# A change to a kernel

A Trainium2 kernel in raw Bass. Each change is traced through the code before it is run; then its result is given, and at the end why.

## The inputs

From the reference program:

~~~python
kernel_name = 'mk_early_fusion_embed_d2_tok_img768_r4_f64e65'
~~~

The reference program's inputs, by name, type and shape:

~~~text
x: float32 [8, 2, 128, 128]
x_txt: int32 [8, 128]
mask_BS_i2_0: int32 [8, 128]
L0_tok_proj_w: float32 [192, 512]
L0_tok_proj_b: float32 [192]
L0_tok_pos_emb: float32 [1, 64, 192]
L0_txt_token_table: float32 [8000, 192]
L0_txt_segm_table: float32 [3, 192]
L0_attn_W_biv: float32 [192, 192]
L0_attn_b_biv: float32 [192]
L0_attn_W_decay: float32 [1, 192]
L0_attn_b_decay: float32 [1]
L0_attn_W_in: float32 [192, 192]
L0_attn_b_in: float32 [192]
L0_ffn_router_w: float32 [192, 8]
L0_ffn_router_b: float32 [8]
L0_ffn_w1: float32 [8, 192, 288]
L0_ffn_b1: float32 [8, 288]
L0_ffn_w2: float32 [8, 288, 192]
L0_ffn_b2: float32 [8, 192]
L1_attn_qkv_w: float32 [576, 192]
L1_attn_proj_w: float32 [192, 192]
L1_attn_proj_b: float32 [192]
L1_ffn_ln_gamma: float32 [192]
L1_ffn_ln_beta: float32 [192]
L1_ffn_router_w: float32 [192, 8]
L1_ffn_w1: float32 [8, 192, 768]
L1_ffn_w2: float32 [8, 768, 192]
~~~

## The kernel

This version passes the check below. Parts that the changes do not touch are left out, as marked.

~~~python
from contextlib import ExitStack
import numpy as np
import concourse.bass as bass
from concourse import mybir
F32 = mybir.dt.float32
BF16 = mybir.dt.bfloat16
I32 = mybir.dt.int32
U32 = mybir.dt.uint32
ALU = mybir.AluOpType
ACT = mybir.ActivationFunctionType
AX = mybir.AxisListType.X
P = 128
B, NPATCH, NTXT, D = 8, 64, 128, 192
T = NPATCH + NTXT
NTOK = B * T
# ... lines 16 to 18 left out
NK = D // KC
# ... lines 20 to 22 left out
NCH = 4
NE = 8
TOPK = 2
NA = TOPK * NJ
# ... lines 27 to 33 stand in the diff
TCH = 64
NCHUNK = T // TCH
PBLK = (8,) * 7
PAIRS = sum(PBLK)
PAIR0 = T - 2 * PAIRS
RING = 4
NV = 2
C1 = 3.140625
C2 = np.pi - C1
MAGIC = 1.5 * 2.0 ** 23
C_ID, C_TRI, C_ONE, C_IOTA, C_MASK = 0, P, 2 * P, 3 * P, 4 * P
# ... lines 45 to 56 left out
def build(nc, x, out):
    ctx = ExitStack()
    with ctx:
        def sb(name, shape, dt=F32):
            return ctx.enter_context(nc.sbuf_tensor(name, shape, dt))
        def sem(name):
            return ctx.enter_context(nc.semaphore(name))
        class Chain:
            def __init__(self, eng, s):
                self.eng, self.sem, self.n = eng, s, 0
            def __call__(self, ins):
# ... lines 68 to 74 stand in the diff
        ident = con[:, C_ID:C_ID + P]
        iota = con[:, C_IOTA:C_IOTA + P]
        sinpos = sb("sinpos", [P, D])
        bp = sb("bp", [P, 2, D])
        h = sb("h", [P, NJ, D])
        xn = sb("xn", [P, NJ, D])
# ... lines 81 to 98 left out
        sd2 = sb("sd2", [P, 2, NJ])
        rs2 = sb("rs2", [P, 2, NJ])
        nm2 = sb("nm2", [P, 2, NJ])
# ... lines 102 to 108 stand in the diff
        ix = sb("ix", [P, NJ, 8], U32)
        ex = sb("ex", [P, NJ, NE + 2])
        idxf = sb("idxf", [P, NJ, 2])
# ... lines 112 to 114 left out
        gate2 = sb("gate2", [P, NJ, TOPK])
# ... lines 116 to 127 left out
        gs = sb("gs", [P, 32])
# ... lines 129 to 131 left out
        xTs = sb("xTs", [P, 2, NK, P])
# ... lines 133 to 135 left out
        def carve(reg, n):
            nonlocal o
            o += n
            return reg[:, o - n:o]
        mraw = carve(reg1, T * NCH * 12)
        Mt = mraw.rearrange("p (t a r c) -> p t a r c", a=NCH, r=3, c=4)
        Mf = mraw.rearrange("p (t a e) -> p e a t", a=NCH, e=12)
        hist = carve(reg1, (T + 1) * NCH * 4).rearrange("p (t a c) -> p t a c", a=NCH, c=4)
        biv = carve(reg1, 3 * NCH * T).rearrange("p (c a t) -> p c a t", c=3, a=NCH)
        dec = carve(reg1, NCH * T).rearrange("p (a t) -> p a t", a=NCH)
        U = NCH * TCH
        def unit(v, n):
            return v.rearrange("p (c a t) -> p c a t", c=n, a=NCH)
        class Buffers:
            def __init__(self, front, back):
                at = 0
                def take(v, n):
                    nonlocal at
                    at += n * U
                    return unit(v[:, at - n * U:at], n)
# ... lines 156 to 160 left out
        prod = carve(reg1, NCH * 12)
        negI = carve(reg1, P)
        LW = P + 2 * NE
        idw = carve(reg1, 3 * LW).rearrange("p (c w) -> p c w", c=3)
        basew = carve(reg1, NCH * 3 * 2 * NE).rearrange("p (t c w) -> p t c w", t=NCH, c=3)
        ODD = (0, 8, 24, 41)
        NODD = ODD[-1]
        podd = carve(reg1, 17 * 48).rearrange("p (i a r c) -> p i a r c", a=NCH, r=3, c=4)
# ... lines 169 to 175 stand in the diff
            return v[:, first * 48:(first + n) * 48].rearrange("p (i a r c) -> p i a r c", a=NCH, r=3, c=4)
        term = [[of_pairs(reg3, (3 * b + k) * PBLK[0], PBLK[0]) for k in range(3)] for b in range(2)]
        comp = [of_pairs(a1f, sum(PBLK[:b]), n) for b, n in enumerate(PBLK[:6])]
# ... lines 179 to 181 left out
        assert o <= NR1
        o = 0
        w1b = carve(reg1, NE * W1R).rearrange("p (e f) -> p e f", e=NE)
        w2b = carve(reg1, NE * (HID1 // HC1) * D).rearrange("p (e c n) -> p e c n", e=NE, n=D)
        o = 0
        patchT = carve(reg1, 4 * PD).rearrange("p (k t) -> p k t", k=4)
        projT = carve(reg1, 4 * D).rearrange("p (k n) -> p k n", k=4)
        lab = carve(reg1, B * NTXT)[0:NSEG, :].bitcast(I32)
        lab2 = carve(reg1, B * NTXT)[0:NSEG, :].bitcast(I32)
        lab3 = carve(reg1, B * NTXT)[0:NSEG, :].bitcast(I32)
        ohl = carve(reg1, B * NTXT)[0:NSEG, :]
        zero = a1[:, 0, :]
        o = NE * W1R + NE * (HID1 // HC1) * D
        xT3 = carve(reg1, NJ * D).rearrange("p (q n) -> p q n", n=3 * P)
        qkvw = carve(reg1, 3 * WQ).rearrange("p (v n) -> p v n", v=3)
        prn = carve(reg1, NK * D)[0:KC, :].rearrange("p (k n) -> p k n", k=NK)
        assert o <= NR1
        w1r = xT[:, :, :].rearrange("p k t -> p (k t)")[:, 0:2 * W1R].rearrange("p (b f) -> p b f", b=2)
        NR2 = NE * NK * HID0 + NE * (HID0 // HC0) * D
        reg2 = sb("reg2", [P, NR2])
        o = 0
        w1a = carve(reg2, NE * NK * HID0)[0:KC + 1, :].rearrange("p (e k f) -> p e k f", e=NE, k=NK)
        w2a = carve(reg2, NE * (HID0 // HC0) * D)[0:KC + 1, :].rearrange("p (e c n) -> p e c n", e=NE, n=D)
        o = 0
        qT = carve(reg2, NK * NTOK)[0:KC, :].rearrange("p (g t) -> p g t", g=NK)
        kb = carve(reg2, NJ * D).rearrange("p (j n) -> p j n", j=NJ)
        vb = carve(reg2, NJ * NK * KV).rearrange("p (j n) -> p j n", n=KV)
# ... lines 209 to 214 stand in the diff
            "p (a v q) -> p a v q", a=NA, v=NV)
        attT = reg3[0:KC + 1, 0:NK * NTOK].rearrange("p (g t) -> p g t", g=NK)
        att = a1
        o = 0
        hact = carve(reg3, HID1)
        hTs = carve(reg3, HID1)
# ... lines 221 to 227 stand in the diff
        ld_ffn0 = sem("ld_ffn0"); ld_attn = sem("ld_attn"); ld_ffn1 = sem("ld_ffn1"); ld_rt = sem("ld_rt")
        zero_ready = sem("zero_ready"); zero_done = sem("zero_done");
        ids_ready = sem("ids_ready"); ohl_ready = sem("ohl_ready")
# ... lines 231 to 250 left out
        xd_written = sem("xd_written")
# ... lines 252 to 254 left out
        slot_ready = sem("slot_ready"); oneP_ready = sem("oneP_ready"); oneS_ready = sem("oneS_ready")
        inv_mm = sem("inv_mm")
        route_done = sem("route_done"); idx2_ready = sem("idx2_ready")
        xs_ready = [sem(f"xs_ready{s}") for s in range(RING)]
        scat = [sem(f"scat{s}") for s in range(RING)]
        tx_mm = sem("tx_mm"); tx_ev = sem("tx_ev"); g1_mm = sem("g1_mm"); act_done = sem("act_done")
        w1r_act = sem("w1r_act"); w1r_dve = sem("w1r_dve")
        th_mm = sem("th_mm"); th_ev = sem("th_ev"); g2_mm = sem("g2_mm"); y_ev = sem("y_ev")
        acc_ld = [sem(f"acc_ld{g}") for g in range(4)]
        att_ones = sem("att_ones"); base1_ready = sem("base1_ready"); pr_read = sem("pr_read")
        kv_mm = sem("kv_mm"); k_ev = sem("k_ev"); v_ev = sem("v_ev"); q_mm = sem("q_mm"); q_ev = sem("q_ev")
        bb_ready = sem("bb_ready"); bias_mm = sem("bias_mm"); rwg_ready = sem("rwg_ready")
        st_mm = sem("st_mm"); st_ev = sem("st_ev"); nd_mm = sem("nd_mm"); att_ready = sem("att_ready")
# ... lines 268 to 270 left out
        block = ctx.enter_context(nc.Block())
        NPAIR = NJ // 2
        NBP = B // 2
        SLOTS = 32
        NGRP = T // SLOTS
        ring = [bank[2 + b][:, :].rearrange("p (t a c) -> p t a c", a=NCH, c=4) for b in range(2)]
        def slot(i):
# ... lines 278 to 283 stand in the diff
        UB = [2, 3, 4, 5, 6, 7, 0, 1, 4, 5, 6, 7]
        RECIP_AT = 18
        XT_BASE = {1: 0, 2: NPAIR, 3: NPAIR + 2}
# ... lines 287 to 296 left out
        def ln_cols(n, g):
            if n == 3:
                return slice(*ACC[g])
            if n == 2:
                return slice(GROUPS[2][g][0], GROUPS[2][g][-1] + 1)
            m = len(GROUPS[n][0])
            return slice(m * g, m * g + m)
        def tok_rows(dram, first=0):
            return dram[first:first + NTOK, :].rearrange("(j p) n -> p j n", p=P)
# ... lines 306 to 325 left out
        def turns_of(act, link, c):
            S = sets[c]
            act.wait_ge(th_ready, c + 1)
            link(nc.scalar.activation(S.yy[:, 0], S.th[:, 1], ACT.Identity, bias=con[:, C_MAGIC:C_MAGIC + 1],
                                      scale=float(1.0 / np.pi)))
            link(nc.scalar.activation(S.yy[:, 0], S.yy[:, 0], ACT.Identity, bias=con[:, C_MAGIC + 1:C_MAGIC + 2]))
            nc.scalar.activation(S.nn[:, 0], S.yy[:, 0], ACT.Copy, scale=-C1)
            nc.scalar.activation(S.nn[:, 1], S.yy[:, 0], ACT.Copy, scale=-C2).then_inc(turns_ready, 1)
        def trig_of(act, link, c):
# ... lines 335 to 338 left out
            nc.scalar.activation(S.trig[:, 2], S.trig[:, 1], ACT.Sin, bias=con[:, C_HPI:C_HPI + 1],
# ... lines 340 to 345 left out
        def turns(l, i):
            return l * sum(1 for n in range(NT) if n % RING == i % RING) + i // RING
        def wait_scatters(eng, l):
            for s in range(RING):
                eng.wait_ge(scat[s], 16 * (sum(1 for i in range(NT) if i % RING == s) * (l + 1)))
        def load_acc(eng, p):
            wait_scatters(eng, 0)
            buf = (xn, a1)[p]
            rows = tok_rows(ybuf, p * NTOK)
            for g, ab in enumerate(ACC):
                js = slice(*ab)
                eng.dma_start(buf[:, js, :], rows[:, js, :]).then_inc(acc_ld[g], 16)
        @block.sync
        def _(sp):
            sp.dma_start(projT, x["projT"].rearrange("(k p) n -> p k n", p=P)).then_inc(ld_patch, 16)
            for q in range(2):
                ts = slice(q * PD // 2, (q + 1) * PD // 2)
                sp.dma_start(patchT[:, :, ts], x["patchT"].rearrange("(k p) t -> p k t", p=P)[:, :, ts]
                             ).then_inc(ld_half[q], 16)
            sp.dma_start(con[:, :], x["consts"]).then_inc(ld_con, 16)
# ... lines 366 to 368 left out
            for k in range(NK):
                rows = slice(k * KC, (k + 1) * KC)
# ... lines 371 to 376 left out
            sp.dma_start(gb2[:, :, :], x["gb2"]).then_inc(ld_rt, 16)
# ... lines 378 to 380 left out
            sp.dma_start(xd[0][NTOK:ROWS, :], zero).then_inc(zero_done, 16)
            sp.dma_start(xd[1][NTOK:ROWS, 0:D], zero).then_inc(zero_done, 16)
            sp.dma_start(xd[1][NTOK:ROWS, D:D2], zero[:, 0:D2 - D]).then_inc(zero_done, 16)
# ... lines 384 to 389 left out
            for g in range(3):
                js = slice(4 * g, 4 * g + 4)
                sp.wait_ge(xn_ready, NJ + 4 * g + 4)
                sp.dma_start(tok_rows(xd[0])[:, js, :], xn[:, js, :]).then_inc(xd_written, 16)
            sp.dma_start(qkvw[:, 0, :], x["qkvT"][0:P, :]).then_inc(ld_attn, 16)
            sp.dma_start(qkvw[:, 1, :], x["qkvT"][D - P:D, :]).then_inc(ld_attn, 16)
            sp.dma_start(qkvw[0:64, 2, :], x["qkvT"][P:D, :]).then_inc(ld_attn, 16)
            sp.dma_start(qkvw[64:P, 2, :], x["qkvT"][0:64, :]).then_inc(ld_attn, 16)
# ... lines 398 to 413 stand in the diff
            wait_scatters(sp, 1)
        @block.gpsimd
        def _(pool):
# ... lines 417 to 421 left out
            for b in range(B):
                pool.indirect_dma_start(xn[:, NPJ + b, :], None, x["table"],
                                        bass.IndirectOffsetOnAxis(ap=ids2[:, b:b + 1], axis=0)
# ... lines 425 to 491 left out
            def expert_dma(l):
                def gather(i):
                    if i >= RING:
                        pool.wait_ge(tx_ev if l else tx_mm, l * NT + i - RING + 1)
                    pool.indirect_dma_start(xs[:, i % RING, 0:(D, D2)[l]], None, xd[l],
                                            bass.IndirectOffsetOnAxis(ap=idxs[:, i:i + 1], axis=0)
                                            ).then_inc(xs_ready[i % RING], 16)
                def scatter(i):
                    pool.wait_ge(y_ev, l * NT + i + 1)
                    if l == 0:
                        pool.indirect_dma_start(ybuf, bass.IndirectOffsetOnAxis(ap=idx2[:, i:i + 1], axis=0),
                                                ys[:, i % RING, :], None).then_inc(scat[i % RING], 16)
                        return
                    if i:
                        pool.wait_ge(scat[(i - 1) % RING], 16 * (turns(l, i - 1) + 1))
                    pool.indirect_dma_start(out, bass.IndirectOffsetOnAxis(ap=idxs[:, i:i + 1], axis=0),
                                            ys[:, i % RING, :], None, compute_op=ALU.add).then_inc(scat[i % RING], 16)
                pool.wait_ge(xd_written, 16 * (3, 6)[l])
# ... lines 510 to 539 left out
        def _(act):
# ... lines 541 to 550 left out
            def ln_std(n, g):
# ... lines 552 to 557 left out
                nc.scalar.activation(sd2[:, 0, js] if n == 4 else std[:, js], mv[:, js, 1], ACT.Sqrt,
                                     bias=con[:, C_EPS:C_EPS + 1]).then_inc(std_ready, 1)
# ... lines 560 to 600 left out
            def bivectors(g):
                for cc in range(3):
                    u = 4 * g + cc
                    act.wait_ge(proj_mm, u + 1)
                    nc.scalar.activation(biv[64:P, cc, :, NPATCH:T],
                                         bank[UB[u]][0:64, :].rearrange("p (a t) -> p a t", a=NCH),
                                         ACT.Copy).then_inc(ev_biv, 1)
            def xt_evac(q):
                act.wait_ge(xt_psum, q + 1)
                col = 256 * (q % NPAIR)
                nc.scalar.activation(xT[0:KC, :, col:col + 256],
                                     bank[q % 2][0:KC, :].rearrange("p (k t) -> p k t", k=NK),
                                     ACT.Copy).then_inc(xT_ready, 1)
# ... lines 614 to 619 left out
            nc.scalar.activation(negI, ident, ACT.Copy, scale=-1.0).then_inc(neg_ready, 1)
# ... lines 621 to 626 left out
            nc.scalar.activation(setA.rd[:, 0], chunk(dec, 0), ACT.Copy, scale=2.0).then_inc(rd_ready, 1)
# ... lines 628 to 651 left out
            nc.scalar.activation(rsum[:, :, :], bank[0][:, n:n + 2 * NE].rearrange("p (v e) -> p v e", v=2),
                                 ACT.Copy).then_inc(rsum_ready, 1)
# ... lines 654 to 659 left out
            def keep_diagonal(c):
# ... lines 661 to 663 left out
                nc.scalar.activation(entries(c, slice(10, 11)),
                                     bank[7][:, 0:U].rearrange("p (e a t) -> p e a t", e=1, a=NCH),
                                     ACT.Copy).then_inc(diag_ev, 1)
            def keep_off(c):
                for r, (bk, sl) in enumerate(((5, slice(1, 5, 3)), (6, slice(6, 10, 3)), (4, slice(2, 9, 6)))):
                    act.wait_ge(asm_mm, 4 * (c - 1) + 2 + r)
                    nc.scalar.activation(entries(c, sl), bank[bk][:, :].rearrange("p (e a t) -> p e a t", e=2, a=NCH),
                                         ACT.Copy).then_inc(off_ev, 1)
# ... lines 672 to 674 left out
            def keep_states(g):
                end = SLOTS * (g + 1)
                read = 2 * (end if end <= PAIR0 else PAIR0 + (end - PAIR0) // 2) + (1 if g + 1 < NGRP else 0)
                for half in range(2):
                    act.wait_ge(scan_self[half], read)
                if g + 1 < NGRP:
                    nc.scalar.activation(hist[:, SLOTS * g + 1:end + 1], ring[g % 2], ACT.Copy).then_inc(hist_copied, 1)
                else:
                    act.wait_ge(odd_mult, 1)
                    nc.scalar.activation(hist[:, SLOTS * g + 2:end + 1:2], ring[g % 2][:, 1:SLOTS:2],
                                         ACT.Copy).then_inc(hist_copied, 1)
            def keep_pairs(b):
                act.wait_ge(pair_mm, b + 1)
                nc.scalar.activation(comp[b].rearrange("p i a r c -> p (i a r c)"), bank[PAIR_BANK[b]][:, 0:48 * PBLK[b]],
                                     ACT.Copy).then_inc(pair_ready, 1)
# ... lines 690 to 716 left out
            def route_share(l):
                act.wait_ge(slot_ready, l + 1)
                for half in range(2):
                    a0, a1_ = half * NAACT // 2, (half + 1) * NAACT // 2
# ... lines 721 to 724 left out
                    nc.scalar.activation(oneA[:, a0:a1_, :], oneA[:, a0:a1_, :], ACT.Relu,
                                         bias=con[:, C_ONE:C_ONE + 1], scale=-1.0).then_inc(oneS_ready, 1)
            def experts(l, func, hid):
                def nonlin(i, p):
                    act.wait_ge(g1_mm, l * NT + i + 1)
                    if hid == HID0:
                        nc.scalar.activation(hact[:, 0:hid], bank[2][:, 0:hid], func).then_inc(act_done, 1)
                    else:
                        half = hid // 2
                        nc.scalar.activation(hT2[:, p, 0:half], bank[2 + 2 * p][:, 0:half], func)
                        nc.scalar.activation(hT2[:, p, half:hid], bank[3 + 2 * p][:, 0:half],
                                             func).then_inc(act_done, 1)
                def copy_w(i, p):
                    e = act.value_load(et[0:1, i:i + 1], min_val=0, max_val=NE - 1)
                    nc.scalar.activation(w1r[:, p, W1R // 2:W1R],
                                         w1b.rearrange("p e f -> p (e f)")[:, bass.ds(e * W1R + W1R // 2, W1R // 2)],
                                         ACT.Copy).then_inc(w1r_act, 1)
                nc.scalar.activation(scr[:, :], con[:, C_ONE:C_ONE + 1], func)
                act.wait_ge(route_done, l + 1)
                if l:
                    act.wait_ge(ld_ffn1, 16 * 4 * NE)
                    copy_w(0, 0)
                    copy_w(1, 1)
                nonlin(0, 0)
                for i in range(NT):
                    if l and i + 2 < NT:
                        copy_w(i + 2, i % 2)
                    if i + 1 < NT:
                        nonlin(i + 1, (i + 1) % 2)
            for ch in range(NCH):
                act.wait_ge(back_mm, 3 + ch)
                nc.scalar.activation(h[:, NPJ + ch:NPJ + ch + 5:4, :].rearrange("p a (n c) -> p a c n", c=3),
                                     bank[TB[ch]][:, 0:3 * LW].rearrange("p (c w) -> p c w", c=3)[:, :, 0:P].rearrange(
                                         "p c (a n) -> p a c n", a=2), ACT.Copy).then_inc(h_added, 1)
            ln_std(2, 1)
# ... lines 760 to 765 left out
            def xt3_evac(q):
                act.wait_ge(xt_psum, XT_BASE[3] + q + 1)
                nc.scalar.activation(xT3[:, q, :], bank[q % 2][:, 0:3 * P], ACT.Copy).then_inc(xT_ready, 1)
            def v_evac(g):
                act.wait_ge(kv_mm, 2 * g + 2)
                for a in range(2):
                    ps = bank[4 + a][:, 0:2 * DL].rearrange("p (j n) -> p j n", j=2)
                    c = slice(3 * a, 3 * a + 7, 6) if g == 0 else slice(6 * g - 5 + a, 6 * g - 1 + a, 3)
                    nc.scalar.activation(lgx[:, c, :], ps[:, :, D:DL], ACT.Copy).then_inc(l3_ev, 1)
                    nc.scalar.activation(vb4[:, 4 * g + a:4 * g + 4:2, :, 0:KC],
                                         ps[:, :, 0:D].rearrange("p j (a n) -> p j a n", a=NK),
                                         ACT.Copy).then_inc(v_ev, 1)
# ... lines 778 to 788 left out
            def att_evac(i):
                act.wait_ge(at_mm, i + 1)
                t = NPJ + 2 * i
                nc.scalar.activation(attT[0:KC, :, t * P:(t + 2) * P],
                                     bank[5][0:KC, :].rearrange("p (g t) -> p g t", g=NK), ACT.Copy).then_inc(at_ev, 1)
                nc.scalar.activation(attT[0:KC, :, i * P:(i + 1) * P],
                                     bank[6][0:KC, 0:2 * P].rearrange("p (g t) -> p g t", g=NK),
                                     ACT.Copy).then_inc(at_ev, 1)
# ... lines 797 to 810 left out
            nc.scalar.activation(h[:, i, :], b0[:, 0:D], ACT.Copy)
            link(nc.scalar.activation(h[:, t:t + 2, :], b1[:, 0:2 * DL].rearrange("p (j n) -> p j n", j=2)[:, :, 0:D],
                                      ACT.Copy))
# ... lines 814 to 817 left out
            experts(1, ACT.Silu, HID1)
        @block.vector
        def _(dve):
# ... lines 821 to 823 left out
            V.memset(xTs[KC:KC + 1, :, 1, :], 1.0).then_inc(ones_ready, 1)
# ... lines 825 to 833 left out
            V.tensor_scalar(ohl, lab2, con[0:NSEG, C_PART:C_PART + 1], None, ALU.is_equal).then_inc(ohl_ready, 1)
# ... lines 835 to 941 left out
            def product(t, entries, s, half):
                ch = slice(2 * half, 2 * half + 2)
                if s:
                    dve.wait_ge(scan_self[half], 2 * s)
                V.tensor_tensor(prodv[:, ch], entries[:, ch], slot(t)[:, ch].unsqueeze(2).to_broadcast([P, 2, 3, 4]),
                                ALU.mult).then_inc(scan_self[half], 1)
            def total(t, s, half):
                ch = slice(2 * half, 2 * half + 2)
                dve.wait_ge(scan_self[half], 2 * s + 1)
                V.tensor_reduce(slot(t)[:, ch, 0:3], prodv[:, ch], AX, ALU.add).then_inc(scan_self[half], 1)
# ... lines 952 to 991 left out
            for half in range(2):
                dve.wait_ge(scan_self[half], 2 * (PAIR0 + PAIRS) - 2)
# ... lines 994 to 999 left out
            V.tensor_reduce(hist[:, i0 + 1:T:2, :, 0:3], dodd, AX, ALU.add).then_inc(odd_ready, 1)
# ... lines 1001 to 1008 left out
            def route(l):
# ... lines 1010 to 1059 left out
                if l == 1:
                    link(V.tensor_tensor(sm[:, 0, :], gate[:, 0, :], gate[:, 1, :], ALU.add))
                    link(V.reciprocal(sm[:, 1, :], sm[:, 0, :]))
                    V.tensor_tensor(gate2[:, 0:NPJ, :].rearrange("p i k -> p k i"), gate[:, :, 0:NJ:3],
                                    sm[:, 1:2, 0:NJ:3].to_broadcast([P, 2, NPJ]), ALU.mult)
                    trios = "p k (i v) -> p k i v"
                    V.tensor_tensor(gate2[:, NPJ:NJ, :].rearrange("p (i v) k -> p k i v", v=2),
# ... lines 1067 to 1071 left out
                link(V.tensor_tensor(cmpv, bank[7][:, 192:192 + NE].unsqueeze(2).to_broadcast(b8),
                                     con[:, C_THR:C_THR + NJ].unsqueeze(1).to_broadcast(b8), ALU.is_gt))
                link(V.tensor_reduce(te[:, 0, 1:NE + 1], cmpv, AX, ALU.add))
                link(V.tensor_tensor_scan(te[:, 1, :], con[:, C_ONE:C_ONE + NE + 1], te[:, 0, :], 0.0,
# ... lines 1076 to 1108 left out
                slot_v, pad, fold, row = (rt[:, q, 0:32] for q in range(4))
                link(V.tensor_reduce(slot_v, inv[:, :, 0:2], AX, ALU.add))
                V.tensor_scalar(pad, slot_v, 0.0, con[:, C_PAD:C_PAD + 1], ALU.is_equal, ALU.mult)
                link(V.tensor_scalar(fold, slot_v, float(NTOK + 1), float(-NTOK), ALU.is_ge, ALU.mult))
                link(V.scalar_tensor_tensor(out=row, in0=pad, scalar=-1.0, in1=fold, op0=ALU.add, op1=ALU.add))
                link(V.tensor_tensor(idxs[:, :], slot_v, row, ALU.add))
                if l == 0:
                    dve.sem_inc(route_done, 1)
                    link(V.tensor_scalar(pad, slot_v, 0.0, None, ALU.is_equal))
                    link(V.tensor_tensor(pad, pad, con[:, C_PADQ:C_PADQ + 32], ALU.mult))
# ... lines 1119 to 1122 left out
                    V.tensor_scalar(sel[:, 1, :], slot_v, float(NTOK + 1), None, ALU.is_ge)
                    link(V.tensor_scalar(sel[:, 0, :], slot_v, float(NTOK + 1), None, ALU.is_lt))
            def experts(l, hid, hc):
# ... lines 1126 to 1143 stand in the diff
                                  w1b.rearrange("p e f -> p (e f)")[:, bass.ds(e * W1R, W1R // 2)]
                                  ).then_inc(w1r_dve, 1)
                def evac_h(i):
                    dve.wait_ge(th_mm, l * NT + i + 1)
                    V.tensor_copy(hTs[0:hc, 0:nhc * P], bank[4][0:hc, 0:nhc * P]).then_inc(th_ev, 1)
                def evac_y(i):
                    s = i % RING
                    dve.wait_ge(g2_mm, l * NT + i + 1)
                    if i >= RING:
                        dve.wait_ge(scat[s], 16 * turns(l, i))
# ... lines 1154 to 1161 stand in the diff
                    if l:
                        copy_w(p, p)
                    evac_x(p, p)
                for i in range(NT):
                    if l == 0:
                        evac_h(i)
                    if i + 2 < NT:
                        evac_x(i + 2, i % 2)
                        if l:
                            copy_w(i + 2, i % 2)
                    evac_y(i)
            route(0)
            V.memset(hTs[KC:KC + 1, 0:3 * P], 1.0)
            experts(0, HID0, HC0)
            V.tensor_scalar(xTs[0:KC, 0, 0, :], con[0:KC, C_ONE:C_ONE + P], gb[:, 1, 0:1], None, ALU.mult)
            V.tensor_scalar(xTs[0:KC, 0, 1, :], con[0:KC, C_ONE:C_ONE + P], gb[:, 1, 1:2], None, ALU.mult)
            for k in range(NK):
                V.tensor_scalar(xTs[0:KC, 1, k, :], con[0:KC, C_ONE:C_ONE + P], gb[:, 2, k:k + 1], None, ALU.mult)
# ... lines 1180 to 1185 left out
            V.tensor_copy(colb[:, :], con[:, C_TOK1:C_TOK1 + NA])
# ... lines 1187 to 1190 left out
            for g, ab in enumerate(ACC):
                dve.wait_ge(acc_ld[g], 16 * 2)
                for k, y in ((0, xn), (1, a1)):
# ... lines 1194 to 1212 left out
            def state(i):
# ... lines 1214 to 1216 left out
                for a in range(2):
                    ins = V.tensor_tensor(kvm[:, i % 2, 2 * a:2 * a + 2],
                                          bank[a][0:KC, 0:2 * KV].rearrange("p (g n) -> p g n", g=NK),
                                          con[0:KC, C_MASK:C_MASK + KV].unsqueeze(1).to_broadcast([KC, NK, KV]),
# ... lines 1221 to 1330 left out
        def _(pe):
# ... lines 1332 to 1355 left out
            def t_pair(n, q):
                m = XT_BASE[n]
                src, cols = xn, (2 * q, 2 * q + 1)
                if n == 2:
                    src = h
# ... lines 1361 to 1365 left out
                if n == 3:
                    two = xn[:, 2 * q:2 * q + 2, :].rearrange("p j n -> p (j n)")
                    for v in range(3):
                        ins = nc.tensor.transpose(bank[q % 2][:, v * P:(v + 1) * P], two[:, v * P:(v + 1) * P], ident)
                    ins.then_inc(xt_psum, 1)
                    return
                for k in range(NK):
                    for jj in range(2):
                        ins = nc.tensor.transpose(bank[q % 2][0:KC, (2 * k + jj) * P:(2 * k + jj + 1) * P],
                                                  src[:, cols[jj], k * KC:(k + 1) * KC], ident)
# ... lines 1376 to 1384 left out
            def ranks(l):
# ... lines 1386 to 1388 left out
                MM(bank[7][:, 96:192], con[:, C_TRI:C_TRI + P], tile_c, start=True, stop=False)
                MM(bank[7][:, 96:192], con[:, C_ONE:C_ONE + P], upto_c, start=False, stop=True)
                MM(bank[7][:, 192:192 + NE], con[:, C_ONE:C_ONE + P], msk[:, 1, :, NJ - 1],
                   start=True, stop=True).then_inc(rank_mm, 1)
                half = NAACT // 2
                order = [*range(NAACT, NAP[l]), *range(half), *range(NAP[l], NA), *range(half, NAACT)]
                keep_busy((16, 14)[l], 2)
                pe.wait_ge(oneB_ready, l + 1)
                for n, a in enumerate(order):
                    if a < NAACT:
                        pe.wait_ge(oneS_ready, 2 * l + a // half + 1)
# ... lines 1400 to 1404 left out
                             oneB[:, a, 0:NV, :].rearrange("p v q -> p (v q)"),
                             start=(n == 0), stop=(n == NA - 1))
                ins.then_inc(inv_mm, 1)
                keep_busy(16, 7)
            def experts(l, hid, hc, w1, w2, biased):
                nhc = hid // hc
                w1v = w1.rearrange("p e k f -> p (e k f)") if l == 0 else None
                w2v = w2.rearrange("p e c n -> p (e c n)")
                def expert_of(i):
                    return pe.value_load(et[0:1, i:i + 1], min_val=0, max_val=NE - 1)
                def t_x(i):
                    s = i % RING
                    pe.wait_ge(xs_ready[s], 16 * (turns(l, i) + 1))
                    if l == 0:
                        for k in range(NK):
# ... lines 1420 to 1427 stand in the diff
                    if l == 0:
                        for k in range(NK):
                            r = rows(k, biased)
                            ins = MM(bank[2][:, 0:hid], xTs[0:r, p, k, :],
                                     w1v[0:r, bass.ds(e * (NK * hid) + k * hid, hid)],
                                     start=(k == 0), stop=(k == NK - 1))
                        ins.then_inc(g1_mm, 1)
# ... lines 1435 to 1450 stand in the diff
                    for c in range(nhc):
                        ins = nc.tensor.transpose(bank[4][0:hc, c * P:(c + 1) * P], hact[:, c * hc:(c + 1) * hc], ident)
                    ins.then_inc(th_mm, 1)
                def g2(i, p, e):
                    if l == 0:
                        pe.wait_ge(th_ev, i + 1)
                    else:
                        pe.wait_ge(act_done, NT + i + 1)
# ... lines 1459 to 1468 stand in the diff
                pe.wait_ge(ld_ffn0 if l == 0 else ld_ffn1, 16 * (2 * NE + 2) if l == 0 else 16 * 4 * NE)
                e = expert_of(0)
                t_x(0)
                t_x(1)
                g1(0, 0, e)
                for i in range(NT):
                    nxt = expert_of(i + 1) if i + 1 < NT else None
                    if i + 2 < NT:
                        t_x(i + 2)
                    if l == 0:
                        t_h(i)
                    if i + 1 < NT:
                        g1(i + 1, (i + 1) % 2, nxt)
                    g2(i, i % 2, e)
                    e = nxt
# ... lines 1484 to 1518 left out
            for k in range(NK):
                MM(bank[0][:, n:n + NE], con[0:KC, C_ONE:C_ONE + P], rw0[0:KC, k, :], start=(k == 0), stop=(k == NK - 1))
# ... lines 1521 to 1523 left out
            def assemble(c):
                S = sets[c]
                def pair_of(bk, n=2):
                    return bank[bk][:, 0:n * U].rearrange("p (e a t) -> p e a t", e=n, a=NCH)
# ... lines 1528 to 1532 left out
                for bk, n in ((4, 2), (7, 1)):
                    MM(pair_of(bk, n), negI, dec2(c, n), start=True, stop=False)
                    MM(pair_of(bk, n), ident, S.cs[:, 0:1].to_broadcast([P, n, NCH, TCH]), start=False, stop=False)
                pe.wait_ge(sqv_ready, c)
                MM(pair_of(4), ident, S.sq[:, 0:2], start=False, stop=True)
                MM(pair_of(7, 1), ident, S.sq[:, 2:3], start=False, stop=True).then_inc(asm_mm, 1)
                pe.wait_ge(vv_ready, c)
                for r, (bk, minus) in enumerate(((5, 0), (6, 0), (4, 1))):
                    if r == 2:
                        pe.wait_ge(diag_ev, c)
                    MM(pair_of(bk), ident, S.vv[:, r:r + 1].to_broadcast([P, 2, NCH, TCH]), start=True, stop=False)
# ... lines 1544 to 1614 left out
            def kv_mms(g):
# ... lines 1616 to 1626 left out
                def halves(r, w):
                    for a in range(2):
                        rs = slice(64 * a, 64 * a + 64)
# ... lines 1630 to 1641 left out
            def q_mms(g):
# ... lines 1643 to 1646 left out
                def half(m):
# ... lines 1648 to 1652 left out
                for m in range(2):
                    for a in range(2):
                        rs = slice(64 * a, 64 * a + 64)
# ... lines 1656 to 1757 left out
def constants():
    c = np.zeros((P, NCONST), np.float32)
    p = np.arange(P)
    c[:, C_ID:C_ID + P] = np.eye(P)
    c[:, C_TRI:C_TRI + P] = (p[:, None] < p[None, :]).astype(np.float32) - 1.0
    c[:, C_ONE:C_ONE + P] = 1.0
    e = np.arange(KC)
    c[:KC, C_MASK:C_MASK + KC] = e[:, None] // HD == e[None, :] // HD
    c[:KC, C_MASK + KC:C_MASK + KV] = e[:, None] // HD == np.arange(KC // HD)[None, :]
    c[:, C_IOTA:C_IOTA + P] = p[None, :]
    c[:, C_THR:C_THR + NJ] = P * np.arange(NJ)[None, :]
    c[:, C_RST:C_RST + NE * NJ] = (np.arange(NE * NJ) % NJ != 0)[None, :]
    c[:, C_TOK:C_TOK + NA] = P * np.arange(NA)[None, :]
    c[:, C_PAD] = NTOK + 1 + p
    c[:, C_PADQ:C_PADQ + 32] = TOPK * NTOK + 1 + P * np.arange(32)[None, :] + p[:, None]
    c[:, C_EPS] = EPS
    c[:, C_HPI] = np.pi / 2
# ... lines 1775 to 1778 left out
    order = np.array([j for i in range(B // 2) for j in (i, NPJ + 2 * i, NPJ + 2 * i + 1)])
    c[:, C_TOK1:C_TOK1 + NA] = P * np.concatenate([order, NJ + order])[None, :]
    pos = np.arange(NTXT, dtype=np.float32)[:, None]
    i = np.arange(D, dtype=np.float32)[None, :]
    angle = pos / np.power(np.float32(10000.0), (np.floor(i / np.float32(2.0)) * np.float32(2.0) / np.float32(D)))
    sinpos = np.where(np.arange(D) % 2 == 0, np.sin(angle), np.cos(angle)).astype(np.float32)
    return c, sinpos
def kernel(**inp):
    import concourse.bacc as bacc
    from concourse.bass_utils import run_bass_kernel_spmd
    a = {k: np.asarray(v) for k, v in inp.items()}
    con, sinpos = constants()
    arr = {"consts": con, "sinpos": sinpos}
    n = 128 // 16
    patches = a["x"].reshape(B, 2, n, 16, n, 16).transpose(0, 1, 2, 4, 3, 5).reshape(B * NPATCH, PD).T
    arr["patchT"] = patches
    arr["projT"] = a["L0_tok_proj_w"].T
    arr["projb"] = a["L0_tok_proj_b"].reshape(D)
    arr["pos"] = a["L0_tok_pos_emb"].reshape(NPATCH, D)
    arr["labels"] = a["mask_BS_i2_0"].reshape(B * NTXT)
    arr["ids"] = a["x_txt"].T
    arr["table"] = a["L0_txt_token_table"]
    arr["segm"] = a["L0_txt_segm_table"]
    wb = a["L0_attn_W_biv"].reshape(NB, 3, D).transpose(2, 1, 0)
    wi = a["L0_attn_W_in"].reshape(NB, 3, D).transpose(2, 1, 0)
    wd = np.repeat(a["L0_attn_W_decay"].T, P, axis=1).reshape(D, 1, P)
    arr["wst"] = np.concatenate([np.concatenate([wb, wi], axis=2), wd], axis=1)
    bb = a["L0_attn_b_biv"].reshape(NB, 3).T
    bi = a["L0_attn_b_in"].reshape(NB, 3).T
    bd = np.repeat(a["L0_attn_b_decay"], P).reshape(1, P)
    arr["wst_b"] = np.concatenate([np.concatenate([bb, bi], axis=1), bd], axis=0)[None]
    arr["rw0"], arr["rb0"] = a["L0_ffn_router_w"], a["L0_ffn_router_b"].reshape(1, NE)
    idw = np.zeros((P, 3, P + 2 * NE), np.float32)
    idw[:, :, 0:P] = np.eye(P)[:, None, :]
    rw = a["L0_ffn_router_w"].reshape(NB, 3, NE)
    idw[0:NB, :, P:P + NE] = rw
    idw[NB:P, :, P + NE:] = rw
    arr["idw"] = idw.reshape(P, -1)
    arr["w1a"], arr["b1a"] = a["L0_ffn_w1"], a["L0_ffn_b1"]
    arr["w2a"], arr["b2a"] = a["L0_ffn_w2"], a["L0_ffn_b2"]
    arr["qkvT"] = np.concatenate([a["L1_attn_qkv_w"].T, a["L1_ffn_router_w"], a["L1_ffn_ln_gamma"].reshape(D, 1)], axis=1)
    arr["prT"], arr["prN"] = a["L1_attn_proj_w"].T, a["L1_attn_proj_w"]
    arr["prb"] = a["L1_attn_proj_b"].reshape(1, D)
# ... lines 1822 to 1828 stand in the diff
    nc = bacc.Bacc("TRN2", target_bir_lowering=False, num_devices=1)
    arrays, aps = {}, {}
    for k, v in arr.items():
        v = np.ascontiguousarray(v)
# ... lines 1833 to 1837 left out
    rows = r.results[0]["out"][0:NTOK].reshape(NJ, P, D)
    patches = rows[0:NPJ].reshape(B, NPATCH, D)
    return np.concatenate([patches, rows[NPJ:NJ]], axis=1)
~~~

## The check

Each version is built for the chip and then run in the instruction-level simulator with its race detector on. The run must end, and the outputs must be finite and agree with the reference within bounds. A version can fail by a data race, a semaphore race, a deadlock, NaN or inf, wrong values, a read of memory that it has not written, or a refusal by the build. The simulator fills memory that was never written with NaN and refuses most reads of bytes that still belong to an earlier tile.

## Change 1, to the kernel above

~~~diff
--- before.py
+++ after.py
@@ -27,7 +27,9 @@
 NT = NTOK * TOPK // P + NE - 1
 HID0, HID1 = 288, 768
 HC0, HC1 = 96, 128
-W1R = HID1 + HID1 // 2
+NK3 = D // 64
+HALF1 = HID1 // 2
+W1R = NK3 * HALF1
 NH, HD = 12, 16
 ROWS = NTOK + P
 EPS = 1e-5
@@ -68,7 +70,8 @@
                 self.n += 1
                 ins.then_inc(self.sem, 1)
                 self.eng.wait_ge(self.sem, self.n)
-        D2 = 2 * P + TOPK
+        DX = D + 64
+        D2 = DX + TOPK
         xd = [nc.dram_tensor(f"xn_rows{l}", [ROWS, w], F32, kind="Internal").ap() for l, w in enumerate((D, D2))]
         ybuf = nc.dram_tensor("expert_rows", [TOPK * NTOK + 32 * P, D], F32, kind="Internal").ap()
         con = sb("con", [P, NCONST])
@@ -102,7 +105,7 @@
         onep = sb("onep", [P, NJ])
         lgx = sb("lgx", [P, NJ, NE])
         base = sb("base", [P, NJ, NE])
-        gb2 = sb("gb2", [P, 2, 2])
+        gb2 = sb("gb2", [P, 2, NK3])
         prw = sb("prw", [KC + 1, NK, DL])
         lgs = sb("lgs", [P, NJ, NE])
         mx = sb("mx", [P, NJ, 8])
@@ -169,7 +172,7 @@
         a1f = a1[:, :, :].rearrange("p j n -> p (j n)")
         setA = Buffers(carve(reg1, 13 * U), carve(reg1, 9 * U))
         assert o <= NR1
-        reg3 = sb("reg3", [P, 2 * HID1 + RING * (D + D2)])
+        reg3 = sb("reg3", [P, max(2 * HID1 + RING * (D + D2), 13 * U)])
         setB = Buffers(reg3[:, 0:13 * U], a1f[:, 0:9 * U])
         sets = (setA, setB, setA)
         def of_pairs(v, first, n):
@@ -209,6 +212,9 @@
         vb4 = vb.rearrange("p (j a) n -> p j a n", a=NK)
         kvm = carve(reg2, 2 * 4 * KV)[0:KC, :].rearrange("p (i a n) -> p i a n", i=2, a=4)
         assert o <= NR2
+        o = 0
+        xT64 = carve(reg2, 2 * NK3 * P).rearrange("p (b k t) -> p b k t", b=2, k=NK3)
+        assert o <= NR2
         oneA = reg3[:, 0:NA * P // 2].bitcast(BF16).rearrange("p (a r) -> p a r", a=NA)
         oneT = reg3[:, NA * P // 2:NA * (P + 32) // 2].bitcast(BF16).rearrange("p (a q) -> p a q", a=NA)
         oneB = a1[:, :, :].rearrange("p j n -> p (j n)")[:, 0:NA * NV * 16].bitcast(BF16).rearrange(
@@ -221,7 +227,9 @@
         hT2 = reg3[:, 0:2 * HID1].rearrange("p (b f) -> p b f", b=2)
         xs = carve(reg3, RING * D2).rearrange("p (s n) -> p s n", s=RING)
         ys = carve(reg3, RING * D).rearrange("p (s n) -> p s n", s=RING)
-        bank = [ctx.enter_context(nc.psum_tensor(f"bank{i}", [P, 512], F32)) for i in range(8)]
+        psum = ctx.enter_context(nc.psum_tensor("bank", [P, 8 * 512], F32))
+        bank = [psum[:, 512 * i:512 * (i + 1)] for i in range(8)]
+        two_banks = [psum[:, 1024 * i:1024 * (i + 1)].rearrange("p (s c) -> p s c", s=2) for i in range(4)]
         ld_con = sem("ld_con"); ld_lab = sem("ld_lab"); ld_ids = sem("ld_ids"); ld_seg = sem("ld_seg")
         ld_patch = sem("ld_patch"); ld_half = [sem(f"ld_half{q}") for q in range(2)]
         ld_pos = sem("ld_pos"); ld_wst = sem("ld_wst")
@@ -278,6 +286,7 @@
             g, s = divmod((i - 1) % (2 * SLOTS), SLOTS)
             return ring[g][:, s]
         LG_BANK = 6
+        X_BANKS = (0, 2)
         TB = (0, 1, 4, 5)
         PR_BANK = [(4, 7), (4, 7), (4, 7), (0, 1)]
         NAACT, NAP = 10, (13, 12)
@@ -398,16 +407,17 @@
             sp.dma_start(prn, x["prN"].rearrange("(k p) n -> p k n", p=KC)).then_inc(ld_attn, 16)
             load_acc(sp, 0)
             for e in range(NE):
-                sp.dma_start(w1b[:, e, 0:HID1], x["w1b"][e][0:P, :]).then_inc(ld_ffn1, 16)
-                for a in range(2):
-                    fs = slice(a * HID1 // 2, (a + 1) * HID1 // 2)
-                    sp.dma_start(w1b[64 * a:64 * a + 64, e, HID1:W1R], x["w1b"][e][P:D, fs]).then_inc(ld_ffn1, 16)
+                part = w1b[:, e, :].rearrange("p (k f) -> p k f", k=NK3)
+                src = x["w1b"][e].rearrange("(k p) f -> p k f", p=64)
+                sp.dma_start(part[0:64], src[:, :, 0:HALF1]).then_inc(ld_ffn1, 16)
+                sp.dma_start(part[64:P, 0:2], src[:, 1:3, HALF1:HID1]).then_inc(ld_ffn1, 16)
+                sp.dma_start(part[64:P, 2:3], src[:, 0:1, HALF1:HID1]).then_inc(ld_ffn1, 16)
                 sp.dma_start(w2b[:, e, :, :], x["w2b"][e].rearrange("(c p) n -> p c n", p=HC1)).then_inc(ld_ffn1, 16)
             sp.wait_ge(xn5_ready, NJ)
             sp.dma_start(tok_rows(xd[1][:, 0:D]), xn[:, :, :]).then_inc(xd_written, 16)
-            sp.dma_start(tok_rows(xd[1][:, D:2 * P]), xn[:, :, P:D]).then_inc(xd_written, 16)
+            sp.dma_start(tok_rows(xd[1][:, D:DX]), xn[:, :, 0:DX - D]).then_inc(xd_written, 16)
             sp.wait_ge(gate_ready, 1)
-            sp.dma_start(tok_rows(xd[1][:, 2 * P:D2]), gate2[:, :, :]).then_inc(xd_written, 16)
+            sp.dma_start(tok_rows(xd[1][:, DX:D2]), gate2[:, :, :]).then_inc(xd_written, 16)
             sp.wait_ge(res_done, NBP)
             sp.dma_start(tok_rows(out), h[:, :, :]).then_inc(stored, 16)
             sp.wait_ge(stored, 16)
@@ -1126,18 +1136,20 @@
                 nhc = hid // hc
                 def evac_x(i, p):
                     dve.wait_ge(tx_mm, l * NT + i + 1)
-                    src = bank[p][:, 0:2 * P].rearrange("p (k t) -> p k t", k=NK)
                     if l == 0:
+                        src = bank[p][:, 0:2 * P].rearrange("p (k t) -> p k t", k=NK)
                         V.tensor_copy(xTs[0:KC, p, :, :], src[0:KC]).then_inc(tx_ev, 1)
                     else:
-                        dst = xTs[:, p, :, :]
-                        row = xs[:, i % RING, 2 * P:D2]
+                        dst = xT64[:, p, :, :].rearrange("p k (s t) -> p k s t", s=2)
+                        src = two_banks[X_BANKS[i == 1]]
+                        row = xs[:, i % RING, DX:D2]
                         link(V.tensor_tensor(gs[:, i:i + 1], row[:, 0:1], sel[:, 0, i:i + 1], ALU.mult))
                         V.scalar_tensor_tensor(out=gs[:, i:i + 1], in0=row[:, 1:2], scalar=sel[:, 1, i:i + 1],
                                                in1=gs[:, i:i + 1], op0=ALU.mult, op1=ALU.add)
-                        V.tensor_scalar(dst[:, 0, :], src[:, 0, :], gb2[:, 0, 0:1], gb2[:, 1, 0:1], ALU.mult, ALU.add)
-                        V.tensor_scalar(dst[:, 1, :], src[:, 1, :], gb2[:, 0, 1:2], gb2[:, 1, 1:2],
-                                        ALU.mult, ALU.add).then_inc(tx_ev, 1)
+                        for k in range(NK3):
+                            ins = V.tensor_scalar(dst[:, k], src[:, :, 64 * k:64 * k + 64], gb2[:, 0, k:k + 1],
+                                                  gb2[:, 1, k:k + 1], ALU.mult, ALU.add)
+                        ins.then_inc(tx_ev, 1)
                 def copy_w(i, p):
                     e = dve.value_load(et[0:1, i:i + 1], min_val=0, max_val=NE - 1)
                     V.tensor_copy(w1r[:, p, 0:W1R // 2],
@@ -1154,8 +1166,9 @@
                     if l == 0:
                         V.tensor_copy(ys[:, s, :], bank[6][:, 0:D]).then_inc(y_ev, 1)
                     else:
-                        V.tensor_scalar(ys[:, s, :], bank[6][:, 0:D], gs[:, i:i + 1], None,
-                                        ALU.mult).then_inc(y_ev, 1)
+                        link(V.tensor_scalar(ys[:, s, :], bank[6][:, 0:D], gs[:, i:i + 1], None, ALU.mult))
+                        V.scalar_tensor_tensor(out=ys[:, s, :], in0=bank[7][:, 0:D], scalar=gs[:, i:i + 1],
+                                               in1=ys[:, s, :], op0=ALU.mult, op1=ALU.add).then_inc(y_ev, 1)
                 if l:
                     dve.wait_ge(ld_ffn1, 16 * 4 * NE)
                 for p in range(2):
@@ -1420,8 +1433,16 @@
                             ins = nc.tensor.transpose(bank[s % 2][0:KC, k * P:(k + 1) * P],
                                                       xs[:, s, k * KC:(k + 1) * KC], ident)
                     else:
-                        nc.tensor.transpose(bank[s % 2][:, 0:P], xs[:, s, 0:P], ident)
-                        ins = nc.tensor.transpose(bank[s % 2][:, P:2 * P], xs[:, s, P:2 * P], ident)
+                        if i >= 2:
+                            pe.wait_ge(tx_ev, NT + (i - 1 if i > 2 else 1))
+                        dst = two_banks[X_BANKS[i == 1]]
+                        for k in range(NK3):
+                            for a in range(2):
+                                rs = slice(64 * a, 64 * a + 64)
+                                ins = nc.tensor.transpose(
+                                    dst[:, a, 64 * k:64 * k + 64],
+                                    xs[rs, s, 64 * k:64 * k + P],
+                                    con[rs, C_ID + 64 * a:C_ID + 64 * a + 64])
                     ins.then_inc(tx_mm, 1)
                 def g1(i, p, e):
                     pe.wait_ge(tx_ev, l * NT + i + 1)
@@ -1435,16 +1456,14 @@
                         return
                     pe.wait_ge(w1r_act, i + 1)
                     pe.wait_ge(w1r_dve, i + 1)
-                    half = nhc // 2
-                    def h_of(c):
-                        return bank[2 + 2 * p + c // half][:, (c % half) * P:(c % half + 1) * P]
-                    for c in range(nhc):
-                        MM(h_of(c), w1r[:, p, c * hc:(c + 1) * hc], xTs[:, p, 0, :], start=(c % half == 0), stop=False)
-                    for c in range(half):
-                        for a in range(2):
-                            rs = slice(64 * a, 64 * a + 64)
-                            ins = MM(h_of(c + half * a), w1r[rs, p, HID1 + c * hc:HID1 + (c + 1) * hc],
-                                     xTs[rs, p, 1, :], start=False, stop=(c == half - 1))
+                    for c in range(nhc // 2):
+                        for k in range(NK3):
+                            for a in range(2):
+                                rs = slice(64 * a, 64 * a + 64)
+                                col = k * HALF1 + c * hc
+                                ins = MM(bank[2 + 2 * p + a][:, c * P:(c + 1) * P], w1r[rs, p, col:col + hc],
+                                         xT64[rs, p, k, :], start=(c == 0 and k == 0),
+                                         stop=(c == nhc // 2 - 1 and k == NK3 - 1))
                     ins.then_inc(g1_mm, 1)
                 def t_h(i):
                     pe.wait_ge(act_done, l * NT + i + 1)
@@ -1459,10 +1478,17 @@
                     if l or i:
                         pe.wait_ge(y_ev, l * NT + i)
                     for c in range(nhc):
-                        r = hc + 1 if (c == nhc - 1 and biased) else hc
-                        ins = MM(bank[6][:, 0:D], (hTs if l == 0 else hT2[:, p])[0:r, c * P:(c + 1) * P],
-                                 w2v[0:r, bass.ds(e * (nhc * D) + c * D, D)],
-                                 start=(c == 0), stop=(c == nhc - 1))
+                        if l == 0:
+                            r = hc + 1 if (c == nhc - 1 and biased) else hc
+                            ins = MM(bank[6][:, 0:D], hTs[0:r, c * P:(c + 1) * P],
+                                     w2v[0:r, bass.ds(e * (nhc * D) + c * D, D)],
+                                     start=(c == 0), stop=(c == nhc - 1))
+                            continue
+                        for a in range(2):
+                            rs = slice(64 * a, 64 * a + 64)
+                            ins = MM(bank[6 + a][:, 0:D], hT2[rs, p, c * P:(c + 1) * P],
+                                     w2v[rs, bass.ds(e * (nhc * D) + c * D, D)],
+                                     start=(c == 0), stop=(c == nhc - 1))
                     ins.then_inc(g2_mm, 1)
                 pe.wait_ge(route_done, l + 1)
                 pe.wait_ge(ones_ready, 1)
@@ -1822,7 +1848,7 @@
     g = a["L1_ffn_ln_gamma"].reshape(NK, KC).T
     be = a["L1_ffn_ln_beta"].reshape(NK, KC).T
     arr["gb"] = np.stack([g, be, a["L1_attn_proj_b"].reshape(NK, KC).T], axis=1)
-    arr["gb2"] = np.stack([np.stack([v[0:P], np.concatenate([v[P:D], v[P:D]])], axis=1)
+    arr["gb2"] = np.stack([np.concatenate([v.reshape(NK3, 64).T, np.roll(v.reshape(NK3, 64), -1, axis=0).T], axis=0)
                            for v in (a["L1_ffn_ln_gamma"], a["L1_ffn_ln_beta"])], axis=1)
     arr["rw1"] = a["L1_ffn_router_w"]
     arr["w1b"], arr["w2b"] = a["L1_ffn_w1"], a["L1_ffn_w2"]
~~~

### Trace

1. Hunks in order.
   - Constants: NK3 = 3, HALF1 = 384, W1R = 1152 (the old value was 768 + 384 = 1152).
   - D2 = 192 + 64 + 2 = 258, as before (256 + 2).
   - gb2 grows to [P, 2, 3].
   - reg3 takes the maximum with 13*U.
   - xT64 is new, carved at offset 0 of reg2: 2*3*128 = 768 columns.
   - PSUM becomes one tensor of 4096 columns, viewed as `bank` and `two_banks`. X_BANKS = (0, 2).
   - SP DMAs: w1b is re-laid, and the xd[1] columns D:DX are filled from `xn[:, :, 0:DX - D]`.
   - DVE: `evac_x` reads two banks and writes xT64. `evac_y` adds banks 6 and 7.
   - PE: `t_x` issues six transposes over two banks with a new wait, `g1` uses 64-row tiles, and `g2` fills banks 6 and 7.
   - Host: gb2 is built with a roll.

2. Sizes. reg3 is max(1536 + 4*450 = 3336, 13*256 = 3328) = 3336 columns, so setB fits and nothing grows. gb2 gains 8 bytes per partition. PSUM is 4096*4 = 16 KiB, exactly the eight banks, and `bank[i]` starts at 2 KiB * i. These close.

3. Does the weight layout agree with the activations? On partitions 0..63, `part[0:64]` holds w1 block k, hidden 0..383, at slot k. On partitions 64..127, slots 0 and 1 hold blocks 1 and 2, and slot 2 holds block 0, all for hidden 384..767. A transpose of `xs[rs, s, 64 * k:64 * k + P]` puts features 64k.. on partitions 0..63 and 64(k+1).. on 64..127. For k = 2 the upper features are columns 192..255, which `xn[:, :, 0:DX - D]` fills with features 0..63. The host's `np.roll(..., -1, axis=0)` gives gamma and beta the same order. The values agree.

4. Do the load counts still match? Each expert adds three w1b loads and one w2b load, so 4 * 8 * 16 meets `16 * 4 * NE`. The second layer adds three xd_written increments to the first three, which gives `(3, 6)[l]`. The gate columns written at DX:D2 are those `row = xs[:, i % RING, DX:D2]` reads. Closed.

5. Do two row tiles write one bank? The Trainium skill's PSUM page warns that TensorE writes from different row tiles must not share a bank at once. In `t_x`, a = 0 goes to `dst[:, 0, ...]` and a = 1 to `dst[:, 1, ...]`, which are different banks. In `g1` the target is `bank[2 + 2 * p + a]`, and in `g2` it is `bank[6 + a]`. Each row tile keeps its own bank. The start flag comes once per bank: c = 0 and k = 0 in `g1`, c = 0 in `g2`. Closed.

6. Is xT64 safe over qT? PE reads qT for attention, while DVE writes xT64 only after `tx_mm` of a layer-1 tile, whose transposes follow PE's attention work in program order. Reuse of half p: `evac_x(2, 0)` waits for tx_mm NT + 3. t_x(2) is issued after g1(0), and matmuls complete in program order, so g1(0) has read its half. All 128 partitions of the three slots are written before g1 reads them. Closed for the PE readers shown.

7. `evac_y`: the first instruction goes through `link`, so the second reads a completed ys. Bank 7 is reused by g2(i) only after `pe.wait_ge(y_ev, l * NT + i)`, and that increment sits on the bank-7 reader. Closed.

8. Now the reuse of the transpose banks. `X_BANKS[i == 1]` selects two_banks[0] (banks 0 and 1) for tile 0, two_banks[2] (banks 4 and 5) for tile 1, and banks 0 and 1 again for tiles 2, 3, 4 and so on. g1(1) writes banks 4 and 5 only after waiting for tx_ev NT + 2, so tile 1 has been evacuated by then. From tile 2 onward there is a single buffer: from tile 3 on, tile i needs tile i-1 to have been read.

9. Values of tx_ev: tile j's evacuation brings it to NT + j + 1, as `pe.wait_ge(tx_ev, l * NT + i + 1)` in g1 confirms. The new wait is `NT + (i - 1 if i > 2 else 1)`.
   - i = 2: waits NT + 1, tile 0 evacuated. That is the last user of banks 0 and 1, so it is right.
   - i = 3: waits NT + 2, tiles 0 and 1 evacuated. The last user is tile 2, whose evacuation gives NT + 3.
   - i = 4: waits NT + 3, but tile 3 needs NT + 4.
   The last tile, i = NT-1, is likewise one short.

10. Does another wait supply the missing order for i = 3? PE order is t_x(0), t_x(1), g1(0), t_x(2), g1(1), g2(0), t_x(3).
    - g1(1) waits tx_ev NT + 2 and w1r counts of 2, all from before evac_x(2).
    - g2(0) waits `act_done` NT + 1, from ACT's nonlin(0), which needs only g1(0), and `y_ev` NT, left from layer 0.
    - t_x(3) waits xs_ready[3]. Gather 3 has i < RING, so it has no tx_ev wait.
    - g1(2), which waits NT + 3, is issued after t_x(3).
    Nothing puts evac_x(2) before t_x(3).

11. Does i = 4 gain order from y_ev? g2(1) waits y_ev NT + 1, from evac_y(0). DVE order is evac_x(2), copy_w(2), evac_y(0), evac_x(3), copy_w(3), evac_y(1). So evac_x(2) is covered but evac_x(3) is not, and g1(2) waits only NT + 3. The gather of tile 4 waits tx_ev NT + 1. The gap repeats at every later tile: PE transposes tile i into banks 0 and 1 while DVE's three `tensor_scalar` reads of tile i-1 may still be pending.

12. The access pair is a PE write of `dst[:, a, 64 * k:64 * k + 64]` against a DVE read of `src[:, :, 64 * k:64 * k + 64]`: same banks, same bytes, same quadrants. The skill's PSUM page says hardware does not arbitrate a TensorE write against a VectorE read of one bank and quadrant. tx_mm orders tile 2's write before its read, but nothing orders that read before tile 3's write. Whether values also spoil depends on timing. The missing order does not.

13. Weighing: layout, load counts, row-tile banks and aliases close. The wait in `t_x` is one tile short from i = 3 on, and no other semaphore replaces it. No cycle of waits arises. The forecast is a data race on PSUM banks 0 and 1, met first at tile 3 of layer 1.

Verdict before the run: it fails with a data race (chance of passing: 4 in 100).

### Result

The version was refused by the build.

~~~text
AssertionError: matmul with a register-addressed operand needs every operand at partition 0; lhsT starts at partition 64
  line 1343, in build: @block.tensor
  line 1783, in _: experts(1, HID1, HC1, w1b, w2b, False)
  line 1508, in experts: g2(i, i % 2, e)
  line 1489, in g2: ins = MM(bank[6 + a][:, 0:D], hT2[rs, p, c * P:(c + 1) * P],
~~~

## Trying a fix

The refused `MM` in `g2` takes `w2v[rs, bass.ds(e * (nhc * D) + c * D, D)]`, whose column comes from the register `e`. The build accepts such a matmul only with all operands at partition 0. With a = 1, `rs` is 64..127, so `lhsT` `hT2[rs, ...]` starts at 64, as the message says, and the weight does too. The change's `for a in range(2)` in `g2` set this off. `g1` also uses row 64, but its `w1r` columns are static. A repair needs partition 0 operands or a static copy of w2; one 128-row matmul into bank 6 needs no buffer. `evac_y` must then stop adding bank 7. Steps 9 to 11 hold separately: `t_x(i)` needs `tx_ev` NT + i from tile 3 on.

~~~diff
--- before.py
+++ after.py
@@ -1167,7 +1167,6 @@
                         V.tensor_copy(ys[:, s, :], bank[6][:, 0:D]).then_inc(y_ev, 1)
                     else:
-                        link(V.tensor_scalar(ys[:, s, :], bank[6][:, 0:D], gs[:, i:i + 1], None, ALU.mult))
-                        V.scalar_tensor_tensor(out=ys[:, s, :], in0=bank[7][:, 0:D], scalar=gs[:, i:i + 1],
-                                               in1=ys[:, s, :], op0=ALU.mult, op1=ALU.add).then_inc(y_ev, 1)
+                        V.tensor_scalar(ys[:, s, :], bank[6][:, 0:D], gs[:, i:i + 1], None,
+                                        ALU.mult).then_inc(y_ev, 1)
                 if l:
                     dve.wait_ge(ld_ffn1, 16 * 4 * NE)
@@ -1435,5 +1434,5 @@
                     else:
                         if i >= 2:
-                            pe.wait_ge(tx_ev, NT + (i - 1 if i > 2 else 1))
+                            pe.wait_ge(tx_ev, NT + (i if i > 2 else 1))
                         dst = two_banks[X_BANKS[i == 1]]
                         for k in range(NK3):
@@ -1485,9 +1484,7 @@
                                      start=(c == 0), stop=(c == nhc - 1))
                             continue
-                        for a in range(2):
-                            rs = slice(64 * a, 64 * a + 64)
-                            ins = MM(bank[6 + a][:, 0:D], hT2[rs, p, c * P:(c + 1) * P],
-                                     w2v[rs, bass.ds(e * (nhc * D) + c * D, D)],
-                                     start=(c == 0), stop=(c == nhc - 1))
+                        ins = MM(bank[6][:, 0:D], hT2[:, p, c * P:(c + 1) * P],
+                                 w2v[:, bass.ds(e * (nhc * D) + c * D, D)],
+                                 start=(c == 0), stop=(c == nhc - 1))
                     ins.then_inc(g2_mm, 1)
                 pe.wait_ge(route_done, l + 1)
~~~

Every register-addressed matmul in `g2` now starts at partition 0, and those of layer 1 sum all 128 rows in bank 6, the only bank that `evac_y` reads. The stronger wait orders tile i-1's evacuation before tile i's transposes. It closes no cycle: `evac_x(i - 1)` needs only transposes and `g2` work issued earlier. The remaining risk is an alias or a reuse of banks 4 and 5 behind left-out lines, which the refusal hid; a pass is likelier. Chance of passing: 77 in 100.

The patched version passed the check.

The pass confirms that the build accepts `g2` with all operands at partition 0 and that bank 6 alone gives right values; the patched version was not run on a chip. The refusal is cured by giving up the change's split of `g2` over banks 6 and 7. "one 128-row matmul" is six per tile, one for each c. The new `tx_ev` wait adds only the missing order, but no run tested it alone. The try's "needs only transposes and `g2` work issued earlier" leaves out one wait: from i = 8 on, the `evac_y(i - 4)` that DVE runs before `evac_x(i - 1)` also waits for `scat[s]`. That count comes from scatters of earlier tiles. The order of gathers and scatters on the Pool queue stands in left-out lines, so the absence of a cycle there rests on the passed check.

## Why change 1 failed

The rule that decides the case comes from the message: a register-addressed operand ties every operand of its matmul to partition 0. Before the change `g2` kept it, because its rows were `0:r` in both layers.

The wait in `t_x` has a rule of its own: the last read of banks 0 and 1 must come before the next tile's transposes write them. Since the build refused the failing version, nothing of it reached a chip.

The trace in hindsight. Step 5 missed the refusal, though what it says of the banks holds. It visited `g2`, checked only the target `bank[6 + a]` and the start flag, and closed. It never set `bass.ds(e * (nhc * D) + c * D, D)` beside `rs` at a = 1. The printed code gave a hint: the 64-row matmuls of `g1` read `w1r`, a copy at a fixed address, while the register-addressed ones printed before the change started at row 0. That is a pattern, not the rule; only the message states it.

Step 13 forecast only the race and weighed no refusal, though a refusal while building precedes any run. Steps 8 to 11 hold: at i = 3 the wait is NT + 2, while tile 2's evacuation brings `tx_ev` to NT + 3, and no other printed wait fills the gap. The patched version waits for `NT + (i if i > 2 else 1)`, so it lacks this second fault. The race itself was never shown by a run.

To carry over. When a matmul is split into 64-row tiles, check whether any operand has a register offset such as `bass.ds(e * ...)` while that operand or another of the same matmul starts at a partition other than 0: this builder refuses the combination. Either keep that matmul at partition 0 over all its rows, or copy the selected weights to a fixed address first, as was done for `w1r`.
